# A change to a kernel

A Trainium2 kernel in raw Bass. Each change is traced through the code before it is run; then its result is given, and at the end why.

## The inputs

From the reference program:

~~~python
kernel_name = 'mk_adaln_d1_jaxref_r8_807a4a'
~~~

The reference program's inputs, by name, type and shape:

~~~text
L0_attn_x: float32 [16, 256, 128]
L0_attn_W_Q: float32 [128, 128]
L0_attn_W_K: float32 [128, 128]
L0_attn_W_V: float32 [128, 128]
L0_attn_W_O: float32 [128, 128]
L0_ffn_ln_w: float32 [128]
L0_ffn_Wg: float32 [128, 8]
L0_ffn_bg: float32 [8]
L0_ffn_W1a: float32 [8, 128, 512]
L0_ffn_b1a: float32 [8, 512]
L0_ffn_W1b: float32 [8, 128, 512]
L0_ffn_b1b: float32 [8, 512]
L0_ffn_W2: float32 [8, 512, 128]
L0_ffn_b2: float32 [8, 128]
L0_c: float32 [16, 128]
L0_wmod: float32 [128, 768]
~~~

## The kernel

This version passes the check below. Parts that the changes do not touch are left out, as marked.

~~~python
from contextlib import ExitStack
import numpy as np
import concourse.bass as bass
from concourse import mybir
F32 = mybir.dt.float32
F16 = mybir.dt.float16
BF16 = mybir.dt.bfloat16
I32 = mybir.dt.int32
U32 = mybir.dt.uint32
ALU = mybir.AluOpType
ACT = mybir.ActivationFunctionType
AX = mybir.AxisListType
P = 128
B, S, D = 16, 256, 128
H, DK = 16, 8
E, K, F = 8, 2, 512
NS = S // P
HG = 4
SLOT = P // HG
FB = F // P
TS = 256
NT = (B * S * K + E * (TS - 1)) // TS
EARLY_B = 11
EARLY = -(-(EARLY_B * S * K - E * (TS - 1)) // TS)
REGION = B * S + TS
ROWS = E * REGION + TS
ROWW = D + 4
W_IDX, W_WGT = D, D + 1
NOUT = B * S * K
CHUNK = F // NS
SM_SCALE = float(1.0 / np.sqrt(np.float32(DK)))
EPS_LN = 1e-5
EPS_RMS = float(np.finfo(np.float32).eps)
MASKED = -1e30
ROW = S // 4
NC = S // ROW
PAIRS = 2
# ... lines 38 to 44 left out
AT_CHUNK = {(c, n): FIRST_COL[u] + at for u, unit in enumerate(BY_KEY) for c, n, at in unit}
C_COS, C_SIN, C_E, C_BASE, C_TOK, C_POW, C_EXP, C_J = 0, 8, 24, 32, 40, 44, 48, 50
# ... lines 47 to 49 left out
        self.sem, self.names = sem, names.split()
    def after(self, n, name):
        return times(n, len(self.names), self.names.index(name) + 1)
def times(n, k, c=0):
    if isinstance(n, int):
        return n * k + c
    m, r, unroll = n
    return m * (unroll * k) + (r * k + c)
def plus(n, by):
    if isinstance(n, int):
        return n + by
    m, r, unroll = n
    return m + (r + by) // unroll, (r + by) % unroll, unroll
def due(count):
    return not isinstance(count, int) or count > 0
def build(nc, x_in, wq, wk, wv, wo, ln_w, wg, bg, w1a, b1a, w1b, b1b, w2, b2, c_in, wmod, const32,
          const16, constb, dummy_in, out):
    ctx = ExitStack()
    with ctx:
# ... lines 69 to 72 left out
        def steps(name, names):
            return Steps(sem(name), names)
# ... lines 75 to 104 left out
        mv = sb("mv", [P, 2, NS, 2])
        ve = sb("ve", [P, 2, NS])
        rstd = sb("rstd", [P, 2, NS])
        xhat0 = sb("xhat0", [P, NS, D])
# ... lines 109 to 137 left out
        chosen = sb("chosen", [P, NS, K, E])
# ... lines 139 to 141 left out
        den = sb("den", [P, NS])
        rank = sb("rank", [P, NS, E])
        filled = sb("filled", [P, E])
        at_e = sb("at_e", [P, NS, K, E])
        pos_f = sb("pos_f", [P, NS, K])
        pos_i = sb("pos_i", [P, 2, NS, K], I32)
        tok = c32[:, C_TOK:C_TOK + K * NS].rearrange("p (k s) -> p k s", s=NS)
        send = sb("send", [P, 2, K, NS, ROWW])
        tab = sb("tab", [P, 8, E + 2])
        tab_i = sb("tab_i", [P, 2, E], I32)
        cmp_j = sb("cmp_j", [P, NT + 1, E + 1])
        tj = sb("tj", [P, 5, NT + 1])
        tile_e = sb("tile_e", [P, NT + 1], I32)
        tile_row = sb("tile_row", [P, NT + 1], I32)
        g_in = sb("g_in", [P, 4, NS, ROWW])
        number_of = sb("number_of", [P, 4, NS], I32)
        weight_of = sb("weight_of", [P, 4, NS])
        xt = sb("xt", [P, 2, 2, TS], F16)
        hh = sb("hh", [P, 2, FB, TS], F16)
        hl = sb("hl", [P, 2, FB, TS], F16)
        yb = sb("yb", [P, 2, NS, D])
        silu_a = sb("silu_a", [P, FB, TS])
        later = qk_tok[:].rearrange("p r s h w -> p (r s h w)").bitcast(F32)
        h32 = later[:, 0:FB * TS].rearrange("p (f t) -> p f t", t=TS)
        y_sb = later[:, FB * TS:FB * TS + 4 * NS * D].rearrange("p (r s d) -> p r s d", s=NS, d=D)
# ... lines 167 to 170 left out
        y_in = last(0, 8).rearrange("p (r s k d) -> p r s k d", s=NS, k=K, d=D)
# ... lines 172 to 174 left out
        banks = [ctx.enter_context(nc.psum_tensor(f"bank{i}", [P, 512], F32)) for i in range(8)]
        row_bank, col_bank = banks[0:2], banks[2:4]
        o_bank, chain_a, chain_b, tail_bank = banks[4:8]
        chain_b16 = chain_b[:].bitcast(F16)
# ... lines 179 to 194 left out
        vecn = steps("vecn", "stats0 stats1 aggr0 aggr1 xhat0 xhat1")
# ... lines 196 to 198 left out
        pool0 = steps("pool0", "turn0 turn1 qlo0 klo0 qlo1 klo1")
        low_weights = sem("low_weights")
        rows_ready, max_ready = sem("rows_ready"), sem("max_ready")
        max_turned = sem("max_turned")
        cols_ready, probs_ready, probs_used, group_saved = sem("cols_ready"), sem("probs_ready"), sem("probs_used"), sem("group_saved")
        pe3a = steps("pe3a", "o on_t")
        pe_wo, gated_ready = sem("pe_wo"), sem("gated_ready")
        vec3a = steps("vec3a", "rs on")
        act3a = steps("act3a", "on_sb")
        pool3a = steps("pool3a", "resid")
        pe3b = steps("pe3b", "xn_t logits")
        vec3b = steps("vec3b", "stats0 stats1 aggr0 aggr1 xhat0 xhat1 ms")
        vec_xn = steps("vec_xn", "xn0 xn1")
        logits_ready = sem("logits_ready")
        vec3c = steps("vec3c", "max0 max1 idx0 idx1 chosen member gap")
        act3b = steps("act3b", "sq0 sq1")
        act_xn = steps("act_xn", "xn_t xn_hi")
        gap_exp = sem("gap_exp")
        act_place = steps("act_place", "copy")
# ... lines 218 to 224 stand in the diff
        padded = sem("padded")
        g_arrived = [sem(f"g_arrived{r}") for r in range(4)]
        named = steps("named", "number weight")
        pe_x = sem("pe_x")
        act_x = sem("act_x")
        pe_ab, act_silu, vec_h, act_hh, vec_hl = sem("pe_ab"), sem("act_silu"), sem("vec_h"), sem("act_hh"), sem("vec_hl")
        pe_y, vec_y, act_y = sem("pe_y"), sem("vec_y"), sem("act_y")
        y_sent = [sem(f"y_sent{r}") for r in range(4)]
        y_back = [sem(f"y_back{r}") for r in range(4)]
        pool_sum, vec_gate, vec_res = sem("pool_sum"), sem("vec_gate"), sem("vec_res")
        out_done = [sem(f"out_done{r}") for r in range(4)]
        N_CONST = 3
        N_MOE_CONST = 4
        def pipeline(iteration):
            for i in range(-3, B + 4):
                iteration(i, *(0 <= i + n < B for n in (-4, -3, -2, -1, 0, 1, 2, 3)))
        def norms_of(norm, routing):
            return slice(0 if norm else 1, 2 if routing else 1)
        def pair_of(b, half):
# ... lines 244 to 290 left out
        w2_v = w2.rearrange("e (h c f) d -> e h f c d", h=NS, f=P)
        block = ctx.enter_context(nc.Block())
        @block.sync
        def _(sp):
# ... lines 295 to 311 left out
            def iteration(i, sending, placing, routing, closing, s2, s1, s0, norm):
# ... lines 313 to 321 left out
                if norm:
                    b = i + 3
                    par = b % 2
                    if due(b - 1):
                        sp.wait_ge(low_weights, b - 1)
                    sp.dma_start(wstage[:, par, 0, :], w1a_v[b // 2, par]).then_inc(wstage_in[par], 16)
                    sp.dma_start(wstage[:, par, 1, :], w1b_v[b // 2, par]).then_inc(wstage_in[par], 16)
                    sp.dma_start(wstage[:, par, 2, :].rearrange("p (c d) -> p c d", d=D), w2_v[b // 2, par]).then_inc(wstage_in[par], 16)
                if i == B - 1:
                    sp.wait_ge(early_table.sem, len(early_table.names))
                    sp.wait_ge(sent[0], 64 * ((EARLY_B + 1) // 2))
                    sp.wait_ge(sent[1], 64 * (EARLY_B // 2))
                    for n in range(4):
                        load(tile_number(n))
                if s2:
                    if due(pool3b.after(i - 2, "shifted")):
# ... lines 338 to 348 left out
            def load(j):
                r = j[1]
                if due(times(plus(j, -4), 1, 1)):
                    sp.wait_ge(pe_x, times(plus(j, -4), 1, 1))
                    sp.nop(nofuse=True)
                    sp.wait_ge(named.sem, named.after(plus(j, -4), "weight"))
                    sp.nop(nofuse=True)
                v = sp.value_load(tile_row[0:1, bass.ds(times(j, 1), 1)], min_val=0, max_val=ROWS - TS)
                sp.dma_start(g_in[:, r, :, :], rows[bass.ds(v, TS), :].rearrange("(s p) w -> p s w", p=P)).then_inc(g_arrived[r], 16)
            def pad_experts():
                ends = [sp.alloc_register(f"end{n}") for n in range(4)]
                for first in range(0, E, 4):
                    sp.load(ends, tab_i[0:1, 0, first:first + 4])
                    for end in ends:
                        v = sp.snap(end, min_val=0, max_val=ROWS - TS)
                        sp.dma_start(rows[bass.ds(v, TS), :].rearrange("(s p) w -> p s w", p=P), dummy_sb[:]).then_inc(padded, 16)
            def place_max(b, half):
                pair = pair_of(b, half)
                sp.wait_ge(max_turned, 2 * b + half + 1)
                for c in range(NC):
                    to = qk_t[2 * SLOT * pair + 3 * DK + c:2 * SLOT * pair + 2 * SLOT:SLOT, b % 3, 0:HG, :]
                    for n in range(2):
                        at = ROW * c + SLOT * n
                        sp.dma_start(to[:, :, at:at + SLOT], nmax_t[SLOT * n + 3 * DK + c:P:ROW, b % 2, pair]).then_inc(max_in[half][b % 2], 16)
# ... lines 373 to 376 left out
            sp.wait_ge(sent[0], 64 * B // 2)
            sp.wait_ge(sent[1], 64 * B // 2)
# ... lines 379 to 383 left out
            back = outs.rearrange("(p b s k) d -> b p s k d", s=NS, p=P, k=K)
            def finish(n):
                m, r, _ = n
                if due(times(plus(n, -4), 1, 1)):
                    sp.wait_ge(pool_sum, times(plus(n, -4), 1, 1))
# ... lines 389 to 393 left out
        def _(pool):
# ... lines 395 to 400 left out
            nc.gpsimd.memset(send[:], 0.0).then_inc(init_pool, 1)
# ... lines 402 to 404 left out
            def send_rows(b, n):
                s, k = n // K, n % K
                pool.wait_ge(vec_place.sem, vec_place.after(b, "pos_i"))
                pool.wait_ge(act_place.sem, act_place.after(b, "copy"))
                pool.nop(nofuse=True)
                pool.indirect_dma_start(out=rows, out_offset=bass.IndirectOffsetOnAxis(ap=pos_i[:, b % 2, s, k:k + 1], axis=0),
                                        in_=send[:, b % 2, k, s, :], in_offset=None).then_inc(sent[b % 2], 16)
            def iteration(i, sending, placing, routing, closing, s2, s1, s0, norm):
                bn, b0, b1, bb, bs, bz = i + 3, i + 2, i + 1, i - 2, i - 3, i - 4
# ... lines 414 to 419 left out
                if s1:
                    at = slice(CHUNK * b1, CHUNK * b1 + CHUNK)
                    pool.wait_ge(act0.sem, act0.after(b1, "w_hi"))
                    nc.gpsimd.tensor_tensor(we_lo[:, :, at], wstage[:, b1 % 2], we_hi[:, :, at], ALU.subtract).then_inc(low_weights, 1)
                if routing:
                    pool.wait_ge(gated_ready, bb + 1)
                    xs = x_sb[:, NS * bb:NS * bb + NS, :]
                    nc.gpsimd.tensor_tensor(xs, xs, gated[:], ALU.add).then_inc(pool3a.sem, 1)
                if sending:
                    send_rows(bz, 0)
                if placing:
                    pool.wait_ge(act_xn.sem, act_xn.after(bs, "xn_hi"))
                    words = send[:, bs % 2, 0, :, 0:D].bitcast(F16)
                    nc.gpsimd.tensor_tensor(words[:, :, D:2 * D], xn[:], words[:, :, 0:D], ALU.subtract).then_inc(low_xn, 1)
                if norm or routing:
                    norms = norms_of(norm, routing)
                    pool.wait_ge(var_ready, i + 4)
                    nc.gpsimd.tensor_tensor(rstd[:, norms], ve[:, norms], power[:, norms], ALU.pow).then_inc(rstd_ready, 1)
# ... lines 438 to 442 left out
                if routing:
                    par = bb % 2
                    pool.wait_ge(vec3b.sem, vec3b.after(bb, "xhat1"))
                    nc.gpsimd.tensor_tensor(h_s[:], xhat3[:], mod_b[:, par, 2 * D:3 * D].unsqueeze(1).broadcast_to([P, NS, D]), ALU.mult).then_inc(pool3b.sem, 1)
                    pool.wait_ge(pool3b.sem, pool3b.after(bb, "scaled"))
                    nc.gpsimd.tensor_tensor(h_m[:], h_s[:], mod_b[:, par, D:2 * D].unsqueeze(1).broadcast_to([P, NS, D]), ALU.add).then_inc(pool3b.sem, 1)
# ... lines 449 to 455 left out
                if placing and i >= B:
                    pool.wait_ge(vec3c.sem, vec3c.after(bs, "gap"))
# ... lines 458 to 469 left out
            def add_turned(b, s):
                pool.wait_ge(vec0.sem, vec0.after(b, f"sin{s}"))
                nc.gpsimd.tensor_tensor(turned[:, s], turn_c[:, s], turn_s[:, s], ALU.add).then_inc(pool0.sem, 1)
# ... lines 473 to 480 left out
            def name_rows(j):
                m, r, _ = j
                pool.wait_ge(g_arrived[r], times((m, 0, 1), 16, 16))
                if due(times((m, 0, 1), 32)):
                    pool.wait_ge(y_sent[r], times((m, 0, 1), 32))
                pool.nop(nofuse=True)
                nc.gpsimd.tensor_copy(number_of[:, r], g_in[:, r, :, W_IDX].bitcast(I32)).then_inc(named.sem, 1)
                nc.gpsimd.tensor_copy(weight_of[:, r], g_in[:, r, :, W_WGT]).then_inc(named.sem, 1)
            def scatter(j, more=True):
                r = j[1]
                if more:
                    name_rows(plus(j, 2))
# ... lines 493 to 503 left out
            def finish(n):
                m, r, _ = n
                pool.wait_ge(y_back[r], times((m, 0, 1), 16, 16))
                if due(times(plus(n, -4), 1, 1)):
                    pool.wait_ge(vec_gate, times(plus(n, -4), 1, 1))
                nc.gpsimd.tensor_tensor(ysum[:, r], y_in[:, r, :, 0, :], y_in[:, r, :, 1, :], ALU.add).then_inc(pool_sum, 1)
            in_fours(pool, 0, B, finish)
        @block.scalar
        def _(act):
# ... lines 513 to 521 left out
            nc.scalar.activation(w_t[:], banks[2][:].rearrange("p (n d) -> p n d", d=D), ACT.Copy).then_inc(setup_act.sem, 1)
            act.wait_ge(setup_vec.sem, 2)
            act.wait_ge(init_pool, 4)
            def iteration(i, sending, placing, routing, closing, s2, s1, s0, norm):
                b0, b1, ba, bb, bs = i + 2, i + 1, i - 1, i - 2, i - 3
# ... lines 527 to 529 left out
                if i == -1:
                    act.wait_ge(setup_pe.sem, 4)
                    nc.scalar.activation(b1_sb[:], o_bank[:, 0:2 * E * FB].rearrange("p (n c) -> p n c", n=2), ACT.Copy).then_inc(setup_act.sem, 1)
                for k in range(NK):
                    if i >= B:
                        tile_step(*tile_of(i, k))
                    if s2:
                        act.wait_ge(cols_ready, NK * i + k + 1)
                        if due(HG * (2 * i + k // 6 - 1)):
# ... lines 539 to 541 left out
                    if closing:
                        if k == 5:
                            act.wait_ge(probs_used, HG * 2 * (ba + 1))
                            nc.scalar.activation(o_t[:, ba % 2], o_bank[:].rearrange("p (g t) -> p g t", t=S), ACT.Copy).then_inc(group_saved, 1)
                        if k == 11:
                            act.wait_ge(pe3a.sem, pe3a.after(ba, "on_t"))
                            nc.scalar.activation(on_sb[:], tail_bank[:, 0:S], ACT.Copy).then_inc(act3a.sem, 1)
                    if placing:
                        if k == 3:
                            act.wait_ge(pe3b.sem, pe3b.after(bs, "xn_t"))
                            nc.scalar.activation(xn_t[:], tail_bank[:, 0:S], ACT.Copy).then_inc(act_xn.sem, 1)
                            if due(64 * (bs // 2)):
                                act.wait_ge(sent[bs % 2], 64 * (bs // 2))
                            nc.scalar.activation(send[:, bs % 2, 0, :, 0:D].bitcast(F16)[:, :, 0:D], xn[:], ACT.Copy).then_inc(act_xn.sem, 1)
                        if k == 7:
                            act.wait_ge(low_xn, bs + 1)
                            nc.scalar.activation(send[:, bs % 2, 1, :, 0:D].bitcast(F16), send[:, bs % 2, 0, :, 0:D].bitcast(F16), ACT.Copy).then_inc(act_place.sem, 1)
                        if k == 9 and i < B:
                            act.wait_ge(vec3c.sem, vec3c.after(bs, "gap"))
# ... lines 561 to 565 left out
                    if s1 and k == 1:
                        act.wait_ge(later_turned, b1 + 1)
                        if due(b1 - 2):
                            act.wait_ge(cols_ready, NK * (b1 - 2))
                        nc.scalar.activation(qk_t[:, b1 % 3, :, P:], chain_b16.rearrange("p (j t) -> p j t", t=P), ACT.Copy).then_inc(later_saved, 1)
                    if s0:
# ... lines 572 to 574 left out
                        if k == 8:
                            act.wait_ge(wstage_in[b0 % 2], 48 * (b0 // 2 + 1))
                            nc.scalar.activation(we_hi[:, :, CHUNK * b0:CHUNK * b0 + CHUNK], wstage[:, b0 % 2], ACT.Copy).then_inc(act0.sem, 1)
                        if k == 5:
                            act.wait_ge(v_ready, 2 * (b0 + 1))
                            if due(2 * HG * (b0 - 2)):
                                act.wait_ge(probs_used, 2 * HG * (b0 - 2))
                            for n in range(2):
                                rows_n = slice(ROW * n, ROW * n + ROW)
                                nc.scalar.activation(v_aug[rows_n, b0 % 3, :, :, :, 2 * DK * n:2 * DK * n + DK], tail_bank[rows_n, 0:S].rearrange("p (c j g w) -> p c j g w", j=HG, g=PAIRS, w=DK), ACT.Copy).then_inc(act0.sem, 1)
                        if k in (6, 7):
                            t = (6, 7).index(k)
                            act.wait_ge(pool0.sem, pool0.after(b0, f"turn{t}"))
                            slots = qk_tok[:, b0 % 2, t].rearrange("p h (c w) -> p h c w", w=DK)
                            nc.scalar.activation(slots[:, H:, 0:2, :], turned[:, t, H:].unsqueeze(2).broadcast_to([P, H, 2, DK]), ACT.Copy).then_inc(act0.sem, 1)
                        if k == 10:
                            act.wait_ge(pe0.sem, pe0.after(b0, "t0"))
                            if due(b0 - 2):
                                act.wait_ge(cols_ready, NK * (b0 - 2))
                            nc.scalar.activation(qk_t[:, b0 % 3, :, 0:P], chain_b16.rearrange("p (j t) -> p j t", t=P), ACT.Copy).then_inc(act0.sem, 1)
                if i == B - 1:
                    save_x(tile_number(0))
            def save_x(j):
# ... lines 598 to 604 stand in the diff
                    act.wait_ge(pe_y, times(plus(j, -2), 1, 1))
                nc.scalar.activation(hh[:, j[1] % 2, f], h32[:, f], ACT.Copy).then_inc(act_hh, 1)
            def weigh(j):
                r = j[1]
                if due(times((j[0], 0, 1), 32)):
                    act.wait_ge(y_sent[r], times((j[0], 0, 1), 32))
                act.wait_ge(vec_y, times(j, 1, 1))
                act.wait_ge(named.sem, named.after(j, "weight"))
                for s in range(NS):
                    nc.scalar.activation(y_sb[:, r, s], yb[:, r % 2, s], ACT.Copy, scale=weight_of[:, r, s:s + 1]).then_inc(act_y, 1)
            known_experts, read_next_experts, read_first_experts = experts_of(act)
            def tile_step(j, f, more=True):
                e = known_experts(j)[0]
                act.wait_ge(pe_ab, times(j, FB, f + 1))
                if due(times(plus(j, -1), FB, f + 1)):
                    act.wait_ge(vec_h, times(plus(j, -1), FB, f + 1))
                nc.scalar.activation(silu_a[:, f], banks[f][:, 0:TS], ACT.Silu, bias=b1_sb[:, 0, bass.ds(e * FB + f, 1)]).then_inc(act_silu, 1)
                if f == 1 and more:
                    save_x(plus(j, 1))
                if f == 2 and due(times(plus(j, -1), 1)):
                    weigh(plus(j, -2))
# ... lines 626 to 647 left out
        def _(vec):
# ... lines 649 to 656 left out
            def moments(b, vecs, st, mv):
                vec.wait_ge(vecs.sem, vecs.after(b, "stats1"))
                vec.nop(nofuse=True)
                for s in range(NS):
                    nc.vector.bn_aggr(mv[:, s], st[:, s]).then_inc(vecs.sem, 1)
            def variance(i, norm, routing):
                norms = norms_of(norm, routing)
                if norm:
                    vec.wait_ge(vecn.sem, vecn.after(i + 3, "aggr1"))
                if routing:
                    vec.wait_ge(vec3b.sem, vec3b.after(i - 2, "aggr1"))
                nc.vector.scalar_tensor_tensor(out=ve[:, norms], in0=mv[:, norms, :, 1], scalar=EPS_LN, in1=mv[:, norms, :, 1], op0=ALU.add, op1=ALU.max).then_inc(var_ready, 1)
            def normed(i, b, vecs, mv, rstd, xhat):
                vec.wait_ge(rstd_ready, i + 4)
                for s in range(NS):
                    nc.vector.tensor_scalar(xhat[:, s], x_sb[:, NS * b + s, :],
                                            mv[:, s, 0:1], rstd[:, s:s + 1], ALU.subtract, ALU.mult).then_inc(vecs.sem, 1)
# ... lines 674 to 690 left out
            def max_of(b, u):
# ... lines 692 to 694 left out
                if u == 0 and due(b):
# ... lines 696 to 698 left out
            def turn_max(b, half):
                vec.wait_ge(max_ready, NQ * b + LAST_QUERY[half] + 1)
                if due(b // 2):
# ... lines 702 to 711 left out
            def gate_out(b):
                par = b % 2
                vec.wait_ge(pe_wo, b + 1)
                vec.wait_ge(mod_in[par], 16 * (b // 2 + 1))
                nc.vector.tensor_tensor(gated[:], tail_bank[:, 0:S].rearrange("p (s d) -> p s d", d=D),
                                        mod_b[:, par, 0:D].unsqueeze(1).broadcast_to([P, NS, D]), ALU.mult).then_inc(gated_ready, 1)
            def mean_square(b):
                vec.wait_ge(act3b.sem, act3b.after(b, "sq1"))
                nc.vector.tensor_scalar(ms[:], ssum[:], 1.0 / D, EPS_RMS, ALU.mult, ALU.add).then_inc(vec3b.sem, 1)
# ... lines 721 to 724 left out
            def route(b, part):
                if part == 0:
                    vec.wait_ge(pe3b.sem, pe3b.after(b, "logits"))
                    nc.vector.tensor_tensor(logits[:], chain_a[:, 0:NS * E].rearrange("p (s e) -> p s e", e=E),
                                            bg_sb[:].unsqueeze(1).broadcast_to([P, NS, E]), ALU.add).then_inc(logits_ready, 1)
                if part == 1:
                    vec.wait_ge(logits_ready, b + 1)
                    vec.nop(nofuse=True)
                    for s in range(NS):
                        nc.vector.max(top[:, s], logits[:, s]).then_inc(vec3c.sem, 1)
                    vec.wait_ge(vec3c.sem, vec3c.after(b, "max1"))
                    vec.nop(nofuse=True)
                    for s in range(NS):
                        nc.vector.max_index(top_i[:, s], top[:, s], logits[:, s]).then_inc(vec3c.sem, 1)
                if part == 2:
                    vec.wait_ge(vec3c.sem, vec3c.after(b, "idx1"))
                    nc.vector.tensor_tensor(chosen[:], c32[:, C_E:C_E + E].unsqueeze(1).unsqueeze(1).broadcast_to([P, NS, K, E]),
                                            top_i[:, :, 0:K].unsqueeze(3).broadcast_to([P, NS, K, E]), ALU.is_equal).then_inc(vec3c.sem, 1)
                    vec.wait_ge(vec3c.sem, vec3c.after(b, "chosen"))
                    nc.vector.tensor_tensor(member[:], chosen[:, :, 0], chosen[:, :, 1], ALU.add).then_inc(vec3c.sem, 1)
                    nc.vector.tensor_tensor(gap[:], top[:, :, 1], top[:, :, 0], ALU.subtract).then_inc(vec3c.sem, 1)
            def place(b):
                if b == EARLY_B:
                    vec.wait_ge(early_table.sem, early_table.after(0, "count"))
                vec.wait_ge(pe_rank.sem, pe_rank.after(b, "ranks"))
                nc.vector.tensor_tensor(rank[:], chain_a[:, 0:NS * E].rearrange("p (s e) -> p s e", e=E),
# ... lines 751 to 756 stand in the diff
                    vec.wait_ge(gap_exp, b + 1)
                    nc.vector.tensor_scalar(den[:], egap[:], 1.0, None, ALU.add).then_inc(vec_place.sem, 1)
# ... lines 759 to 771 stand in the diff
                bn, b0, b1, ba, bb, bs = i + 3, i + 2, i + 1, i - 1, i - 2, i - 3
                if i == -2:
                    set_up()
                if i == 0:
                    vec.wait_ge(moe_consts_in, 16 * N_MOE_CONST)
                if i == B - 2:
                    count_early()
                if i == B:
                    read_first_experts()
                for k in range(NK):
                    if i >= B:
                        tile_step(*tile_of(i, k))
                    if s1:
                        max_of(b1, k)
                        if k in LAST_QUERY:
                            turn_max(b1, LAST_QUERY.index(k))
                    if norm:
                        if k == 2:
                            if bn == 0:
                                vec.wait_ge(x_in0, 16)
                            if bn == 2:
                                vec.wait_ge(x_in1, 16)
# ... lines 794 to 801 stand in the diff
                        if k == 3:
                            vec.wait_ge(pool3a.sem, pool3a.after(bb, "resid"))
                            statistics(bb, vec3b, st3)
                        if k == 4:
                            moments(bb, vec3b, st3, mv[:, 1])
                        if k == 6:
                            normed(i, bb, vec3b, mv[:, 1], rstd[:, 1], xhat3)
                        if k == 10:
                            mean_square(bb)
                    if (norm or routing) and k == 4:
                        variance(i, norm, routing)
                    if s0:
                        if k in (4, 5):
                            turn(b0, (4, 5).index(k))
                        if k in (6, 7):
# ... lines 817 to 822 stand in the diff
                        if k == 7:
                            route(bs, 0)
                            route(bs, 1)
                        if k == 8:
                            route(bs, 2)
                        if k == (10 if i < B else 11):
                            place(bs)
                    if sending and k < 3:
                        place_rows(i - 4, k)
                    if i == B - 1 and k == 0:
                        first_tiles()
                    if i == B + 2 and k == NK - 1:
                        last_tiles(0)
                    if i == B + 3:
                        last_tiles(k + 1)
            def set_up():
                vec.wait_ge(setup_pe.sem, 3)
                nc.vector.tensor_scalar(scale_in[:], banks[1][:, B:2 * B], 1.0, None, ALU.add).then_inc(setup_vec.sem, 1)
                nc.vector.tensor_copy(shift_in[:], banks[1][:, 0:B]).then_inc(setup_vec.sem, 1)
                nc.vector.tensor_copy(mod_sb[:], banks[3][0:B, :]).then_inc(setup_vec.sem, 1)
# ... lines 843 to 852 left out
                for n, g in ((0, 0), (1, 3)):
                    nc.vector.scalar_tensor_tensor(out=gate[:, g], in0=h_s[0:B, n, :], scalar=-1.0, in1=gated[0:B, n, :], op0=ALU.add, op1=ALU.mult).then_inc(setup_vec.sem, 1)
                nc.vector.tensor_scalar(gate[:, 2], gate[:, 2], 1.0, None, ALU.add).then_inc(setup_vec.sem, 1)
                vec.wait_ge(consts_in, 16 * N_CONST)
                nc.vector.tensor_copy(filled[:], c32[:, C_BASE:C_BASE + E]).then_inc(init_vec, 1)
# ... lines 858 to 860 left out
            def count_early():
                nc.vector.memset(tab[:], 0.0).then_inc(early_table.sem, 1)
                vec.wait_ge(early_table.sem, early_table.after(0, "clear"))
                vec.wait_ge(vec_place.sem, vec_place.after(EARLY_B - 1, "filled"))
                nc.vector.tensor_tensor(count[:, each], filled[:], base, ALU.subtract).then_inc(early_table.sem, 1)
            def full_tiles(steps):
# ... lines 867 to 869 left out
                nc.vector.tensor_scalar(tab_i[:, 1], tab_i[:, 1], TS.bit_length() - 1, None, ALU.logical_shift_right).then_inc(steps.sem, 1)
# ... lines 871 to 873 left out
            def passed(steps, first, end):
# ... lines 875 to 879 left out
                nc.vector.tensor_reduce(tj[:, 0, 0:n], cmp_j[:, 0:n], AX.X, ALU.add).then_inc(steps.sem, 1)
            def offsets(steps, first, end):
# ... lines 882 to 885 left out
                nc.vector.tensor_reduce(tj[:, 1, 0:n], cmp_j[:, 0:n], AX.X, ALU.add).then_inc(steps.sem, 1)
            def first_rows(steps, first, end):
                n = end - first
                vec.wait_ge(steps.sem, steps.after(0, "offset"))
                nc.vector.scalar_tensor_tensor(out=tj[:, 2, 0:n], in0=iota[:, 0:n], scalar=float(TS), in1=tj[:, 1, 0:n], op0=ALU.mult, op1=ALU.add).then_inc(steps.sem, 1)
                vec.wait_ge(steps.sem, steps.after(0, "row0"))
                nc.vector.tensor_scalar(tj[:, 3, 0:n], tj[:, 2, 0:n], -float(REGION), float(E * REGION), ALU.add, ALU.min).then_inc(steps.sem, 1)
                vec.wait_ge(steps.sem, steps.after(0, "row"))
                nc.vector.tensor_copy(tile_row[:, first:end], tj[:, 3, 0:n]).then_inc(steps.sem, 1)
            def experts(steps, first, end):
                n = end - first
                vec.wait_ge(steps.sem, steps.after(0, "row_i"))
                nc.vector.tensor_scalar(tj[:, 4, 0:n], tj[:, 0, 0:n], -1.0, float(E - 1), ALU.add, ALU.min).then_inc(steps.sem, 1)
                vec.wait_ge(steps.sem, steps.after(0, "expert"))
                nc.vector.tensor_copy(tile_e[:, first:end], tj[:, 4, 0:n]).then_inc(steps.sem, 1)
            def first_tiles():
# ... lines 902 to 905 left out
                nc.vector.tensor_scalar(weight[:, padded_each], tiles[:, padded_each], -float(TS), float(REGION), ALU.mult, ALU.add).then_inc(steps.sem, 1)
                nc.vector.tensor_tensor_scan(ends[:, padded_each], tiles[:, padded_each], zero[:, padded_each], 0.0, ALU.add, ALU.add).then_inc(steps.sem, 1)
# ... lines 908 to 911 left out
                nc.vector.scalar_tensor_tensor(out=left[:, each], in0=tiles[:, each], scalar=float(EARLY), in1=ends[:, each], op0=ALU.add, op1=ALU.subtract).then_inc(steps.sem, 1)
                vec.wait_ge(steps.sem, steps.after(0, "left"))
                nc.vector.scalar_tensor_tensor(out=done[:, each], in0=left[:, each], scalar=0.0, in1=tiles[:, each], op0=ALU.max, op1=ALU.min).then_inc(steps.sem, 1)
            def last_tiles(k):
                steps = last_table
                if k == 0:
                    vec.wait_ge(early_table.sem, len(early_table.names))
                    vec.wait_ge(vec_place.sem, vec_place.after(B - 1, "filled"))
                    nc.vector.tensor_copy(tab_i[:, 0], filled[:]).then_inc(steps.sem, 1)
                    nc.vector.scalar_tensor_tensor(out=count[:, each], in0=filled[:], scalar=float(TS - 1), in1=base, op0=ALU.add, op1=ALU.subtract).then_inc(steps.sem, 1)
# ... lines 922 to 927 left out
                if k == 3:
                    vec.wait_ge(steps.sem, steps.after(0, "left"))
                    nc.vector.tensor_tensor_scan(ends[:, padded_each], left[:, padded_each], zero[:, padded_each], 0.0, ALU.add, ALU.add).then_inc(steps.sem, 1)
# ... lines 931 to 933 left out
                if k == 4:
                    vec.wait_ge(steps.sem, steps.after(0, "net"))
                    nc.vector.tensor_scalar(weight[:, padded_each], net[:, padded_each], float(TS), float(REGION), ALU.mult, ALU.add).then_inc(steps.sem, 1)
# ... lines 937 to 948 left out
            def tile_step(j, f):
                e, _, before_last = known_experts(j)
                finished = due(times(plus(j, -1), 1))
                if f == 0 and finished:
                    bias_out(plus(j, -2), before_last)
                vec.wait_ge(act_silu, times(j, FB, f + 1))
                if due(times(plus(j, -1), FB, f + 1)):
                    vec.wait_ge(vec_hl, times(plus(j, -1), FB, f + 1))
                nc.vector.scalar_tensor_tensor(out=h32[:, f], in0=banks[f][:, TS:2 * TS], scalar=b1_sb[:, 1, bass.ds(e * FB + f, 1)],
                                               in1=silu_a[:, f], op0=ALU.add, op1=ALU.mult).then_inc(vec_h, 1)
                if f >= 2:
                    low(j, f - 2)
                if f == FB - 1:
                    low(j, FB - 2)
                    low(j, FB - 1)
                    read_next_experts(j)
            def tile(j):
                e, last, _ = known_experts(j)
                for f in range(FB):
                    tile_step(j, f)
                return e, last
            def bias_out(j, e):
# ... lines 971 to 978 stand in the diff
                tile(tile_number(n))
            in_fours(vec, EARLY, NT - 1, tile)
            e, last = tile(tile_number(NT - 1))
            bias_out(tile_number(NT - 2), last)
            bias_out(tile_number(NT - 1), e)
            vec.wait_ge(gb_in, 16)
            def finish(n):
                m, r, _ = n
                vec.wait_ge(pool_sum, times(n, 1, 1))
                nc.vector.tensor_tensor(ygate[:, r], ysum[:, r], gb_sb[:, bass.ds(times(n, 1), 1), :].broadcast_to([P, NS, D]), ALU.mult).then_inc(vec_gate, 1)
                vec.wait_ge(vec_gate, times(n, 1, 1))
                if due(times((m, 0, 1), 16)):
                    vec.wait_ge(out_done[r], times((m, 0, 1), 16))
                nc.vector.tensor_tensor(res[:, r], ygate[:, r], x_sb[:, bass.ds(times(n, NS), NS), :], ALU.add).then_inc(vec_res, 1)
            in_fours(vec, 0, B, finish)
        @block.tensor
        def _(pe):
            mm = nc.tensor.matmul
            pe.wait_ge(c_in_sem, 32)
            nc.tensor.transpose(banks[0][:, 0:B], c_sb[:], ident32[0:B, 0:B]).then_inc(setup_pe.sem, 1)
# ... lines 999 to 1009 left out
            def turn_biases():
                pe.wait_ge(b1_in_sem, 32)
                for n in range(2):
                    t = nc.tensor.transpose(o_bank[:, E * FB * n:E * FB * (n + 1)], b1_rows[:, n, :], ident32[0:E * FB, 0:E * FB])
# ... lines 1014 to 1026 left out
            def turn_tile(b, s):
                tok_q = qk_tok[:, b % 2, s].rearrange("p (j g) w -> p j (g w)", g=HG)
                for j in range(2 * HG):
                    t = nc.tensor.transpose(chain_b16[:, P * j:P * j + P], tok_q[:, j, :], ident16)
                return t
            def scores_by_query(b, u):
# ... lines 1033 to 1038 left out
                if due(NQ * b + u - 1):
# ... lines 1040 to 1051 left out
            def scores_by_key(b, k):
# ... lines 1053 to 1055 left out
                if due(NK * b + k - 1):
                    pe.wait_ge(probs_ready, NK * b + k - 1)
                for m, (c, jn, at) in enumerate(BY_KEY[k % 3]):
                    for n in range(2):
                        at_g = SLOT * (2 * pair + n)
                        group = slice(at_g, at_g + SLOT)
                        mm(col_bank[k % 2][ROW * n:ROW * n + ROW, at:at + S - ROW * c], qk_t[group, b % 3, HG + j0 + jn, ROW * c:ROW * c + ROW],
# ... lines 1063 to 1073 left out
            def values(b, half, chunks):
                pair = pair_of(b, half)
                if half == 0 and due(b):
                    pe.wait_ge(group_saved, b)
                pe.wait_ge(probs_ready, NK * b + 6 * (half + 1))
                for c in chunks:
                    for j in range(HG):
                        at = AT_CHUNK[c, j % 2]
                        t = mm(o_bank[SLOT * j:SLOT * j + SLOT, S * pair + ROW * c:S * pair + S], v_aug[:, b % 3, c, j, pair, :],
                               probs[:, 2 * half + j // 2, at:at + S - ROW * c], start=(half == 0 and c == 0), stop=(c == NC - 1), skip_group_check=True)
                        if c == NC - 1:
                            t.then_inc(probs_used, 1)
            def out_rows(b):
                pe.wait_ge(group_saved, b + 1)
                for s in range(NS):
                    for g in range(PAIRS):
                        at = P * (PAIRS * s + g)
                        t = nc.tensor.transpose(tail_bank[:, at:at + P], o_t[:, b % 2, g, P * s:P * s + P], ident32[:])
# ... lines 1092 to 1099 left out
            def iteration(i, sending, placing, routing, closing, s2, s1, s0, norm):
                b0, b1, ba, bb, bs = i + 2, i + 1, i - 1, i - 2, i - 3
# ... lines 1102 to 1108 left out
                for k in range(NK):
# ... lines 1110 to 1123 left out
                    if s0 and k == 0:
                        pe.wait_ge(vecn.sem, vecn.after(b0, "xhat1"))
                        if due(b0):
                            pe.wait_ge(act0.sem, act0.after(b0 - 1, "h32"))
                        if 0 <= bs - 1 < B:
                            pe.wait_ge(vec_place.sem, vec_place.after(bs - 1, "filled"))
                        for s in range(NS):
                            t = nc.tensor.transpose(chain_a[:, P * s:P * s + P], xhat0[:, s], ident32[:])
# ... lines 1132 to 1137 left out
                    if routing and k == 1:
                        pe.wait_ge(act3a.sem, act3a.after(bb, "on_sb"))
                        for s in range(NS):
                            at = slice(P * s, P * s + P)
                            t = mm(tail_bank[:, at], on_sb[:, at], w_t[:, 3], start=(s == 0), stop=True, skip_group_check=True)
# ... lines 1143 to 1147 left out
                    if s0 and k == 3:
# ... lines 1149 to 1151 left out
                        if due(b0):
                            pe.wait_ge(later_saved, b0)
                        project(b0)
                    if placing and k == 3:
                        if routing:
                            pe.wait_ge(gated_ready, bb + 1)
                        pe.wait_ge(vec_xn.sem, vec_xn.after(bs, "xn1"))
# ... lines 1159 to 1161 left out
                    if s0 and k == 5:
                        if placing:
                            pe.wait_ge(act_xn.sem, act_xn.after(bs, "xn_t"))
# ... lines 1165 to 1167 left out
                    if placing and k == 6:
                        pe.wait_ge(act_xn.sem, act_xn.after(bs, "xn_t"))
# ... lines 1170 to 1177 left out
                        out_rows(ba)
                    if s2 and k == 9:
                        values(i, 0, (0,))
                    if s2 and k == 10:
                        values(i, 0, (1, 2, 3))
                    if placing and k == (10 if i < B else 11):
                        pe.wait_ge(logits_ready, bs + 1)
                        ranks(bs)
                    if s0 and k == 10:
                        pe.wait_ge(vec0.sem, vec0.after(b0, "hi0"))
                        pe.wait_ge(pool0.sem, pool0.after(b0, "klo0"))
                        turn_tile(b0, 0).then_inc(pe0.sem, 1)
                    if closing and k == 11:
                        pe.wait_ge(vec3a.sem, vec3a.after(ba, "on"))
                        for s in range(NS):
                            t = nc.tensor.transpose(tail_bank[:, P * s:P * s + P], o_n[:, s], ident32[:])
                        t.then_inc(pe3a.sem, 1)
                if i == B - 1:
                    pe.wait_ge(later_saved, B)
                    turn_rows(tile_number(0))
# ... lines 1198 to 1206 stand in the diff
                        t = nc.tensor.transpose(o[:, TS * h + P * s:TS * h + P * s + P], words[:, D * h:D * h + D], ident16)
                t.then_inc(pe_x, 1)
            known_experts, read_next_experts, read_first_experts = experts_of(pe)
            def tile_step(j, f, more=True):
                e, last, _ = known_experts(j)
                x_hi, x_lo = xt[:, j[1] % 2, 0, :], xt[:, j[1] % 2, 1, :]
                if f == 0:
                    pe.wait_ge(act_x, times(j, 1, 1))
                if due(times(plus(j, -1), FB, f + 1)):
                    pe.wait_ge(vec_h, times(plus(j, -1), FB, f + 1))
                at = bass.ds(e * F + f * P, P)
                for n in range(2):
                    o = banks[f][:, TS * n:TS * n + TS]
                    mm(o, we_hi[:, n, at], x_hi, start=(n == 0), stop=False, skip_group_check=True)
                    mm(o, we_hi[:, n, at], x_lo, start=False, stop=False, skip_group_check=True)
                    t = mm(o, we_lo[:, n, at], x_hi, start=False, stop=True, skip_group_check=True)
                t.then_inc(pe_ab, 1)
                if f == 1 and more:
                    turn_rows(plus(j, 1))
                if f == FB - 1:
                    if due(times(j, 1)):
                        project_out(plus(j, -1), last)
                    read_next_experts(j)
            def tile(j, more=True):
                e = known_experts(j)[0]
                for f in range(FB):
                    tile_step(j, f, more)
                return e
# ... lines 1235 to 1245 stand in the diff
                        o = y[:, D * s:D * s + D]
                        tok_s = slice(P * s, P * s + P)
                        mm(o, hh[:, par, f, tok_s], we_hi[:, 2, at], start=(s == 0 and f == 0), stop=False, skip_group_check=True)
                        mm(o, hh[:, par, f, tok_s], we_lo[:, 2, at], start=False, stop=False, skip_group_check=True)
                        t = mm(o, hl[:, par, f, tok_s], we_hi[:, 2, at], start=False, stop=(f == FB - 1), skip_group_check=True)
                t.then_inc(pe_y, 1)
            pipeline(iteration)
            for n in range(3 * FB, EARLY):
                tile(tile_number(n))
            in_fours(pe, EARLY, NT - 1, tile)
            project_out(tile_number(NT - 1), tile(tile_number(NT - 1), False))
def constants():
    f = np.float32
    theta = (f(1.0) / f(10000.0) ** (np.arange(0, DK, 2, dtype=f) / f(DK))).astype(f)
    angle = np.outer(np.arange(S, dtype=f), theta).astype(f).reshape(NS, P, DK // 2).transpose(1, 0, 2).reshape(P, -1)
    p = np.arange(P)
    c = np.zeros((P, NC32 + P), f)
    c[:, C_COS:C_COS + 8] = np.cos(angle)
    sines = np.sin(angle).reshape(P, NS, 1, DK // 2)
# ... lines 1265 to 1267 left out
    for k in range(K):
        for s in range(NS):
            c[:, C_TOK + k * NS + s] = NS * K * B * p + K * s + k
# ... lines 1271 to 1278 left out
    dummy = np.zeros((TS, ROWW), f)
    dummy[:, W_IDX] = (NOUT + np.arange(TS)).astype(np.int32).view(f)
# ... lines 1281 to 1300 left out
~~~

## The check

Each version is built for the chip and then run in the instruction-level simulator with its race detector on. The run must end, and the outputs must be finite and agree with the reference within bounds. A version can fail by a data race, a semaphore race, a deadlock, NaN or inf, wrong values, a read of memory that it has not written, or a refusal by the build. The simulator fills memory that was never written with NaN and refuses most reads of bytes that still belong to an earlier tile.

## Change 1, to the kernel above

~~~diff
--- before.py
+++ after.py
@@ -218,7 +218,7 @@
         pool3b = steps("pool3b", "scaled shifted rms")
         low_xn = sem("low_xn")
         pe_rank = steps("pe_rank", "ranks")
-        vec_place = steps("vec_place", "rank filled den at w1 pos_f tok w2 pos_i")
+        vec_place = steps("vec_place", "tok rank filled den at w1 pos_f w2 pos_i")
         sent = [sem("sent0"), sem("sent1")]
         early_table = steps("early_table", "clear count count_i tiles_i tiles weight sum cmp e part offset row0 row row_i expert expert_i left done")
         last_table = steps("last_table", "ends count count_i tiles_i tiles left sum next net weight cmp e part offset row0 row row_i expert expert_i")
@@ -598,7 +598,7 @@
                 act.wait_ge(pe_x, times(j, 1, 1))
                 if due(times(plus(j, -2), FB, FB)):
                     act.wait_ge(pe_ab, times(plus(j, -2), FB, FB))
-                nc.scalar.activation(xt[:, j[1] % 2], chain_b16[:, 0:2 * TS].rearrange("p (h t) -> p h t", t=TS), ACT.Copy).then_inc(act_x, 1)
+                nc.scalar.activation(xt[:, j[1] % 2], chain_b16[:, 2 * TS * (j[1] % 2):2 * TS * (j[1] % 2) + 2 * TS].rearrange("p (h t) -> p h t", t=TS), ACT.Copy).then_inc(act_x, 1)
             def high(j, f):
                 act.wait_ge(vec_h, times(j, FB, f + 1))
                 if due(times(plus(j, -2), 1, 1)):
@@ -751,6 +751,11 @@
                                         filled[:].unsqueeze(1).broadcast_to([P, NS, E]), ALU.add).then_inc(vec_place.sem, 1)
                 vec.wait_ge(vec_place.sem, vec_place.after(b, "rank"))
                 nc.vector.tensor_tensor(filled[:], filled[:], chain_a[:, NS * E:(NS + 1) * E], ALU.add).then_inc(vec_place.sem, 1)
+            def number_rows(b):
+                if due(b // 2):
+                    vec.wait_ge(sent[b % 2], 64 * (b // 2))
+                nc.vector.scalar_tensor_tensor(out=send[:, b % 2, :, :, W_IDX].bitcast(I32), in0=tok, scalar=float(NS * K * b), in1=tok,
+                                               op0=ALU.add, op1=ALU.max).then_inc(vec_place.sem, 1)
             def place_rows(b, k):
                 to_send = send[:, b % 2]
                 if k == 0:
@@ -759,13 +764,10 @@
                     nc.vector.tensor_tensor(at_e[:], chosen[:], rank[:].unsqueeze(2).broadcast_to([P, NS, K, E]), ALU.mult).then_inc(vec_place.sem, 1)
                 if k == 1:
                     vec.wait_ge(vec_place.sem, vec_place.after(b, "at"))
-                    if due(b // 2):
-                        vec.wait_ge(sent[b % 2], 64 * (b // 2))
                     nc.vector.reciprocal(to_send[:, 0, :, W_WGT], den[:]).then_inc(vec_place.sem, 1)
                     nc.vector.tensor_reduce(pos_f[:], at_e[:], AX.X, ALU.add).then_inc(vec_place.sem, 1)
-                    nc.vector.scalar_tensor_tensor(out=to_send[:, :, :, W_IDX].bitcast(I32), in0=tok, scalar=float(NS * K * b), in1=tok, op0=ALU.add, op1=ALU.max).then_inc(vec_place.sem, 1)
                 if k == 2:
-                    vec.wait_ge(vec_place.sem, vec_place.after(b, "tok"))
+                    vec.wait_ge(vec_place.sem, vec_place.after(b, "pos_f"))
                     nc.vector.tensor_tensor(to_send[:, 1, :, W_WGT], to_send[:, 0, :, W_WGT], egap[:], ALU.mult).then_inc(vec_place.sem, 1)
                     nc.vector.tensor_copy(pos_i[:, b % 2], pos_f[:]).then_inc(vec_place.sem, 1)
             def iteration(i, sending, placing, routing, closing, s2, s1, s0, norm):
@@ -794,8 +796,6 @@
                             statistics(bn, vecn, st0)
                         if k == 3:
                             moments(bn, vecn, st0, mv[:, 0])
-                        if k == 8:
-                            normed(i, bn, vecn, mv[:, 0], rstd[:, 0], xhat0)
                     if routing:
                         if k == 1:
                             gate_out(bb)
@@ -817,6 +817,10 @@
                             high_queries(b0, (6, 7).index(k))
                     if closing and k == 9:
                         divide(ba)
+                    if norm and k == 9:
+                        normed(i, bn, vecn, mv[:, 0], rstd[:, 0], xhat0)
+                    if placing and k == 9:
+                        number_rows(bs)
                     if placing:
                         if k == 0:
                             scale_norm(bs)
@@ -971,8 +975,8 @@
                 vec.wait_ge(pe_y, times(j, 1, 1))
                 if due(times(plus(j, -2), NS, NS)):
                     vec.wait_ge(act_y, times(plus(j, -2), NS, NS))
-                y = o_bank
-                nc.vector.tensor_tensor(yb[:, j[1] % 2], y[:, 0:NS * D].rearrange("p (s d) -> p s d", d=D),
+                y = o_bank[:, NS * D * (j[1] % 2):NS * D * (j[1] % 2) + NS * D]
+                nc.vector.tensor_tensor(yb[:, j[1] % 2], y.rearrange("p (s d) -> p s d", d=D),
                                         b2_sb[:, bass.ds(e, 1), :].broadcast_to([P, NS, D]), ALU.add).then_inc(vec_y, 1)
             pipeline(iteration)
             for n in range(3 * FB, EARLY):
@@ -1198,9 +1202,9 @@
             def turn_rows(j):
                 r = j[1]
                 pe.wait_ge(g_arrived[r], times((j[0], 0, 1), 16, 16))
-                if due(times(plus(j, -1), 1, 1)):
-                    pe.wait_ge(act_x, times(plus(j, -1), 1, 1))
-                o = chain_b16
+                if due(times(plus(j, -2), 1, 1)):
+                    pe.wait_ge(act_x, times(plus(j, -2), 1, 1))
+                o = chain_b16[:, 2 * TS * (r % 2):2 * TS * (r % 2) + 2 * TS]
                 for h in range(2):
                     for s in range(NS):
                         words = g_in[:, r, s, 0:D].bitcast(F16)
@@ -1235,11 +1239,11 @@
             def project_out(j, e):
                 par = j[1] % 2
                 pe.wait_ge(vec_hl, times(j, FB, FB))
-                if due(times(plus(j, -1), 1, 1)):
-                    pe.wait_ge(vec_y, times(plus(j, -1), 1, 1))
+                if due(times(plus(j, -2), 1, 1)):
+                    pe.wait_ge(vec_y, times(plus(j, -2), 1, 1))
                 if is_tile(j, 0):
                     pe.wait_ge(group_saved, B)
-                y = o_bank
+                y = o_bank[:, NS * D * par:NS * D * par + NS * D]
                 for f in range(FB):
                     at = bass.ds(e * F + f * P, P)
                     for s in range(NS):
~~~

### Trace

1. The hunks, in order.
- `vec_place` names: "tok" moves from seventh to first; still nine names.
- `save_x`: reads half `j[1] % 2` of `chain_b16` (bank 6), 512 f16 columns each.
- New `number_rows(b)`: waits on `sent[b % 2]`, writes `send[:, b % 2, :, :, W_IDX]`, increments `vec_place`.
- `place_rows`: k == 1 loses the `sent` wait and the tok write; k == 2 waits on "pos_f".
- `normed` for `xhat0` leaves k == 8.
- It returns at k == 9, after `divide`; `number_rows(bs)` follows.
- `bias_out`: reads half `j[1] % 2` of `o_bank` (bank 4), 256 f32 columns each.
- `turn_rows`: `act_x` wait relaxed from tile j-1 to j-2; writes half `r % 2` of `chain_b16`.
- `project_out`: `vec_y` wait relaxed from j-1 to j-2; writes half `par` of `o_bank`.

2. Do the `vec_place` counts match the new names? Vector order for batch b: iteration b+3 issues tok (k == 9), then rank and filled (`place`, k == 10 or 11). Iteration b+4 issues den and at (k == 0), w1 and pos_f (k == 1), w2 and pos_i (k == 2). Tok of b+1 comes at k == 9 of iteration b+4, after pos_i of b. For b = 0 the counts are 1 to 9 in name order; b = 15 ends at 144. "pos_i" stays ninth and "filled" becomes third, reached through `after` by name. The k == 2 wait for "pos_f" is count 7, which includes w1 at count 6, so the read of `to_send[:, 0, :, W_WGT]` is covered. The counts agree.

3. The `sent` wait that left `place_rows`. `number_rows(b)` carries the same value, `64 * (b // 2)`, earlier on the vector queue. For b = 2 it waits for `sent[0]` to reach 64, the four sends of batch 0, issued by pool in iteration 4 once pos_i(0) is done. Vector issues pos_i(0) in iteration 4 and the wait in iteration 5. Scalar already has `act.wait_ge(sent[bs % 2], 64 * (bs // 2))` at k == 3 of that iteration, so no printed line forms a cycle. The later writes to `W_WGT` and `pos_i[:, b % 2]` sit behind this wait in the vector queue. `send_rows` waits for "pos_i", count 9, which includes tok. The `W_IDX` word (128) is disjoint from words 0:128 written by scalar and pool. The wait on `memset(send[:])` through `init_pool` for the vector engine is not among the printed lines.

4. `normed` at k == 9. It writes `xhat0` for batch i+3. The PE reads `xhat0` at k == 0 of iteration i+1 behind `vecn.after(b0, "xhat1")`; the `vecn` order stats, aggr, xhat is unchanged. The overwrite of batch i+2's `xhat0` now comes later in the vector queue, behind every wait that preceded it before plus those of `divide`. The `rstd_ready` wait travels inside the function. `mv[:, 0]` is next written at k == 3 of the following iteration, behind the "stats1" wait on `vecn`, whose count includes xhat1. Nothing is lost here.

5. Bounds of the halves. `chain_b16` is 1024 f16 columns; half 1 is 512:1024, bytes 1024 to 2047. `o_bank` half 1 is columns 256:512. Both fit, start word-aligned, and each transpose writes an even run of 128. In both cases the two halves lie in one 2 KiB bank and cover all 128 partitions.

6. Is `turn_rows(j+1)` still ordered after `save_x(j)`? It is called in the PE's `tile_step(j, 1)`. Earlier, `tile_step(j, 0)` has `pe.wait_ge(act_x, times(j, 1, 1))`, count j+1, which means `save_x(j)` is complete. The relaxed wait is therefore redundant. Conversely `save_x(j+1)` waits for `pe_x` at j+2, and `turn_rows(j+2)` follows the wait for `act_x` at j+2. For tile 0, `pe.wait_ge(later_saved, B)` orders the first write after the last attention read. Bank 6 stays exclusive.

7. Is `project_out(j-1)` still ordered after `bias_out(j-2)`, steady state? PE `tile_step(j, 3)` calls `project_out(j-1)`, which waits `vec_hl` at 4j (low of tile j-1) and now `vec_y` at j-2, meaning `bias_out(j-3)`. Vector issues `bias_out(j-2)` at the start of `tile_step(j, 0)`, after low(j-1, 3). PE `tile_step(j, f)` waits `vec_h` only for tile j-1, f+1, and `act_x` for tile j. `save_x(j)` sits in scalar `tile_step(j-1, 1)`, after a `vec_h` wait for tile j-2. None of these reach vector step (j, 0). With j = 5: `project_out(4)` writes columns 0:256 after `vec_y` 3, while `bias_out(3)` reads columns 256:512 and raises `vec_y` to 4. No printed wait orders the two. `read_next_experts` is left out; in this `tile_step` it runs after `project_out`.

8. The last trip. NT = (8192 + 2040) // 256 = 39. PE runs `project_out(37)` inside `tile_step(38, 3)`, then `project_out(38)`, which waits `vec_hl` at 156 and `vec_y` at 37, meaning `bias_out(36)`. Vector finishes `tile(38)`, raising `vec_hl` to 156, and next issues `bias_out(37)`, reading columns 256:512 once `pe_y` reaches 38. Both are released by nearly the same event: the PE starts 24 matmuls into columns 0:256 while vector reads the other half of bank 4. The old wait, `vec_y` at 38, kept them apart.

9. Does a different address save it? The Trainium skill, "PSUM — Partial Sum Buffer", states that a TensorE write and a VectorE read on one bank and quadrant collide even at disjoint columns, and that guarding must go by bank and quadrant. Both accesses span all four quadrants, so the pair in steps 7 and 8 is a bank conflict.

10. Written-bits and same-byte order. `start=(s == 0 and f == 0)` clears the bits of all of bank 4. The previous tile's group is already fully issued, and the same page states matmuls complete in program order, so no open group is broken. For s = 1 the first matmul finds bits clear and overwrites. Only bits are cleared, so the other half's data survive. Same-byte reuse, `project_out(j)` against `bias_out(j-2)`, is held by `vec_y` at j-1. The values are sound apart from the collision.

11. Weighing. The semaphore reorder, the moved `sent` wait, the moved `normed` and the `chain_b16` halves all close on printed lines. What remains is the unordered TensorE write and VectorE read on bank 4, present from `project_out(1)` against `bias_out(0)` onward, with timing overlap most likely at tiles 37 and 38. The pairs are byte-disjoint, so a check that goes by address alone would pass this version; the Trainium skill does not say how the detector tracks PSUM. The forecast is a data race of the PSUM bank-conflict kind on `o_bank`.

Verdict before the run: it fails with a data race (chance of passing: 35 in 100).

### Result

The version failed with a data race.

~~~text
PsumBankConflict: PSUM bank conflict (core 0): DVE READ(bank4) and the earlier PE WRITE(bank4) both use PSUM bank 4, partitions 0-31, and nothing orders them: the earlier instruction is PE instruction #3758 and engine DVE is only synchronized with PE instructions through #3714.
Prior Instruction I-16215 :  PE Matmult out=[dt.float32@bank4_set+384:[[512, 128], [1, 128]]] in=[dt.float16@we_hi_set:R[PE_tmp_16206][[12288, 128], [1, 128]], dt.float16@hl_set+1408:[[2048, 128], [1, 128]]] start_tensor_calc=False stop_tensor_calc=False tile_size=(128, 128) tile_position=(0, 0) 
Current Instruction I-8257 : DVE TensorTensor out=[dt.float32@yb_set:[[512, 128], [1, 256]]] in=[dt.float32@bank4_set:[[512, 128], [1, 256]], dt.float32@b2_sb_set:R[DVE_tmp_8262][[1024, 128], [0, 2], [1, 128]]] op=AluOpType.add  update:S[vec_y]++1
~~~

## Trying a fix

Step 7 found this for `o_bank`. The PE write at `bank4_set+384` with `hl_set+1408` is f = 1, s = 1 in an odd `project_out`; the DVE read of columns 0:256 is an even `bias_out`. Restoring the j-1 `vec_y` wait orders such neighbours; step 6 clears `chain_b16`.

~~~diff
--- before.py
+++ after.py
@@ -1240,6 +1240,6 @@
                 par = j[1] % 2
                 pe.wait_ge(vec_hl, times(j, FB, FB))
-                if due(times(plus(j, -2), 1, 1)):
-                    pe.wait_ge(vec_y, times(plus(j, -2), 1, 1))
+                if due(times(plus(j, -1), 1, 1)):
+                    pe.wait_ge(vec_y, times(plus(j, -1), 1, 1))
                 if is_tile(j, 0):
                     pe.wait_ge(group_saved, B)
~~~

`project_out(j)` now starts after `bias_out(j-1)`, and `bias_out(j)` waits for `pe_y` at j+1, so bank 4 alternates between the engines. The wait cannot close a cycle: `bias_out(j-1)` needs only `project_out(j-1)` and older work. The halves, the row numbering and the later `normed` stay. The run stopped in the tile phase, so a later fault in the `chain_b16` halves or the last trips could still show; steps 2 to 6 find none. Chance of passing: 90 in 100.

The patched version passed the check.

The pass confirms that the restored `vec_y` wait orders bank 4 in the simulator; it was not run on a chip. It cures the fault and gives up the overlap of `project_out(j)` with `bias_out(j-1)`, so the halves of `o_bank` no longer let the two run together. The halves of `chain_b16`, `number_rows` and the later `normed` passed with it, but no run tested any of them alone. The try's reason that no cycle can close was too short: `bias_out(j-1)` also stands behind the vector work of tile j in its queue. `project_out(j)` waits for that work through `vec_hl` in any case, so through that work the wait closes no cycle.

## Why change 1 failed

The rule comes from the Trainium skill, "PSUM — Partial Sum Buffer": a TensorE write and a VectorE read of one bank and quadrant collide even at disjoint columns, so the order has to go by bank and quadrant. Before the change, `pe.wait_ge(vec_y, times(plus(j, -1), 1, 1))` supplied it. On a chip, by that page, accesses that overlap in time raise `PSUM_COLLISION` (status 1004) and mostly give the read wrong data; near the edge of the overlap the data can be wrong without the error.

The trace in hindsight. Steps 7 and 9 decide the case and hold. The message settles step 11's doubt: the detector tracks bank and quadrant, not address alone. Step 11 expected overlap "most likely at tiles 37 and 38", but the reported write is an odd tile and the read an even one, which fits its other pair, `project_out(1)` against `bias_out(0)`. Step 3 (`init_pool`), step 4 (the wait guarding `xhat0`) and step 7 (`read_next_experts`) rested partly on left-out lines. Step 11 therefore said too much when it wrote that the moved `sent` wait and the moved `normed` "all close on printed lines". The patched version keeps `number_rows`, the moved `normed` and the halves of `chain_b16` with the relaxed `act_x` wait, and its pass agrees with steps 2 to 6, in the simulator only.

To carry over. When a change double-buffers a PSUM tile in raw Bass and relaxes the writer's wait from tile j-1 to j-2, check whether both buffers share a bank and quadrant. If they do, some other wait must still keep the TensorE write of tile j and the read of tile j-1 apart, in one order or the other.
